# A change to a kernel

A Trainium2 kernel in raw Bass. Each change is traced through the code before it is run; then its result is given, and at the end why.

## The inputs

From the reference program:

~~~python
kernel_name = 'mk_adj_ffn_d1_adj_256_2352ec'
_drawn_inputs = setup_inputs
def setup_inputs(seed: int = 0):
    np.random.seed(seed)
    _w = jnp.asarray
    def _rec_inputs():
        import jax
        import jax.numpy as jnp
        _gk = jax.random.key(seed)
        x = -0.0005207 + 1.001 * jax.random.normal(jax.random.fold_in(_gk, 1), (64, 256, 256), jnp.float32)
        _a = jax.random.bernoulli(jax.random.fold_in(_gk, 2), 0.015625, (256, 256))
        adj = _a.astype(jnp.int32)
        return x, adj
    x, adj = _rec_inputs()
    def _L0_gnn_setup():
        import jax, jax.numpy as jnp
        import numpy as np
        B, N, IN_F = (8, 1024, 256)
        N_H, D_F = (4, 64)
        NEG_SLOPE = 0.2
        key = jax.random.key(seed)
        k1, k2, k3, k4 = jax.random.split(key, 4)
        h = jax.random.normal(k1, (B, N, IN_F), dtype=jnp.float32)
        adj = jax.random.randint(k2, (N, N), 0, 2, dtype=jnp.int32)
        W = jax.random.normal(k3, (IN_F, N_H * D_F), dtype=jnp.float32) * IN_F ** (-0.5)
        a = jax.random.normal(k4, (N_H, 2 * D_F), dtype=jnp.float32) * D_F ** (-0.5)
        return {'h': h, 'adj': adj, 'W': W, 'a': a}
    _L0_gnn_all = _L0_gnn_setup()
    _L0_gnn_in = {k: v for k, v in _L0_gnn_all.items() if k in ('W', 'a', )}
    del _L0_gnn_all
    def _L0_ffn_setup():
        import jax, jax.numpy as jnp
        import numpy as np
        C = 256
        EPS = 1e-05
        N_ITERS = 30
        def _layernorm(x, w, bias):
            mu = jnp.mean(x, axis=-1, keepdims=True)
            var = jnp.mean(jnp.square(x - mu), axis=-1, keepdims=True)
            return (x - mu) * jax.lax.rsqrt(var + EPS) * w + bias
        key = jax.random.key(seed)
        kx, kw, kb, klw, klb = jax.random.split(key, 5)
        x = jax.random.normal(kx, (8, 2048, C), dtype=jnp.float32)
        bound = 1.0 / np.sqrt(C)
        W = jax.random.uniform(kw, (C, C), minval=-bound, maxval=bound, dtype=jnp.float32)
        b = jax.random.uniform(kb, (C,), minval=-bound, maxval=bound, dtype=jnp.float32)
        ln_w = jnp.ones((C,), dtype=jnp.float32)
        ln_b = jnp.zeros((C,), dtype=jnp.float32)
        return {'x': x, 'ln_w': ln_w, 'ln_b': ln_b, 'W': W, 'b': b}
    _L0_ffn_all = _L0_ffn_setup()
    _L0_ffn_in = {k: v for k, v in _L0_ffn_all.items() if k in ('ln_w', 'ln_b', 'W', 'b', )}
    del _L0_ffn_all
    return {
        "x": x,
        "adj": adj,
        "L0_gnn_W": _L0_gnn_in["W"],
        "L0_gnn_a": _L0_gnn_in["a"],
        "L0_ffn_ln_w": _L0_ffn_in["ln_w"],
        "L0_ffn_ln_b": _L0_ffn_in["ln_b"],
        "L0_ffn_W": _L0_ffn_in["W"],
        "L0_ffn_b": _L0_ffn_in["b"],
    }
def setup_inputs(seed=0):
    import zlib
    import numpy as np
    out = dict(_drawn_inputs(seed))
    spreads = {'L0_ffn_ln_w': (1.0, 0.2), 'L0_ffn_ln_b': (0.0, 0.1)}
    factors = {}
    for name, (base, spread) in spreads.items():
        noise = np.random.default_rng([zlib.crc32(name.encode()), seed]).standard_normal(out[name].shape)
        drawn = base * np.exp(spread * noise) if base else spread * noise
        out[name] = jnp.asarray(drawn.astype(out[name].dtype))
    for name, factor in factors.items():
        out[name] = (out[name] * factor).astype(out[name].dtype)
    return out
~~~

## The kernel

This version passes the check below. Parts that the changes do not touch are left out, as marked.

~~~python
import concourse.bass as bass
import concourse.mybir as mybir
from contextlib import ExitStack
import numpy as np
F32 = mybir.dt.float32
F32R = mybir.dt.float32r
I32 = mybir.dt.int32
ALU = mybir.AluOpType
ACT = mybir.ActivationFunctionType
AX = mybir.AxisListType
P = 128
B, N, C = 64, 256, 256
HEADS, DH = 4, 64
NB = N // P
CB = C // P
EPS = 1e-5
SLOPE = 0.2
STEPS = 30
GAIN = 100.0
MASKED = -1e30
GBODY = 4
HBODY = NB * GBODY
HALVES = NB * B
SD = 2 * HEADS
# ... lines 25 to 41 stand in the diff
        slot(k, s - k * body, lambda l, s=s: 0 <= s - l < total)
    with eng.Fori(peeled, stop) as k:
        for j in range(body):
            slot(k, j, lambda l: True)
    for s in range(stop * body, total + high):
        slot(stop, s - stop * body, lambda l, s=s: 0 <= s - l < total)
def build(nc, x, adj, gnn_w, gnn_a, ln_w, ln_b, ffn_w, ffn_b, x1, out):
    ctx = ExitStack()
    with ctx:
        def sb(name, shape, dt=F32):
            return ctx.enter_context(nc.sbuf_tensor(name, shape, dt))
        def sem(name):
            return ctx.enter_context(nc.semaphore(name))
        ident = sb("ident", [P, P])
        avg = sb("avg", [P, P])
        exponent = sb("exponent", [P, 8])
        eps_t = sb("eps_t", [P, 8])
        gain_t = sb("gain_t", [P, 8])
# ... lines 60 to 62 left out
        adj_i = sb("adj_i", [P, NB, N], I32)
        mask = sb("mask", [P, NB, N])
        edge = sb("edge", [P, NB, N])
        has_edge = sb("has_edge", [P, NB])
        head_rows = sb("head_rows", [16, HEADS])
        w_raw = sb("w_raw", [P, CB, C])
# ... lines 69 to 74 stand in the diff
        b_bc = sb("b_bc", [P, C])
        c_sum = sb("c_sum", [P, C])
        c_bc = sb("c_bc", [P, C])
        xin = sb("xin", [P, 2, NB, C])
        xres = sb("xres", [P, 2, NB, C])
        g_st = sb("g_st", [P, 2, NB, 6])
        g_mv = sb("g_mv", [P, 2, NB, 2])
        g_ve = sb("g_ve", [P, 2, NB])
# ... lines 83 to 113 stand in the diff
        ps_e = ps[:, 3:5, :]
        ps_o = ps[:, 5, :]
        ps_et = ps[:, 6:8, :]
        s_in = sem("weights_loaded")
        s_id = sem("ident_ready")
        s_set = sem("setup_dve")
# ... lines 120 to 123 left out
        s_xres = [sem(f"xres_loaded{r}") for r in range(2)]
# ... lines 125 to 148 left out
        s_rcp = sem("rcp_ready")
        s_rn = sem("rnorm_ready")
        s_att = sem("att_ready")
        s_neg = sem("neg_ready")
# ... lines 153 to 165 stand in the diff
        f_g = sem("silu_done")
# ... lines 167 to 172 stand in the diff
        def graph(t, k, j):
# ... lines 174 to 180 stand in the diff
            sp.dma_start(a_bc[:], gnn_a.rearrange("h (two d) -> h two d", two=2).unsqueeze(0)
                         .to_broadcast([P, HEADS, 2, DH])).then_inc(s_in, 16)
            sp.dma_start(adj_i[:], adj.rearrange("(i p) j -> p i j", p=P)).then_inc(s_in, 16)
            sp.dma_start(w_raw[:], ffn_w.rearrange("(k p) c -> p k c", p=P)).then_inc(s_in, 16)
            sp.dma_start(b_bc[:], ffn_b.unsqueeze(0).to_broadcast([P, C])).then_inc(s_in, 16)
            sp.dma_start(lnw[:], ln_w.rearrange("(k p) -> p k", p=P),
                         allow_slow_non_contiguous=True).then_inc(s_in, 16)
# ... lines 188 to 200 stand in the diff
                if live(1):
                    g, r = j - 1, (j - 1) % 2
# ... lines 203 to 221 stand in the diff
            nc.gpsimd.memset(head_rows[:], 0.0).then_inc(s_id, 1)
            pool.wait_ge(s_id, 2)
            nc.gpsimd.affine_select(out=ident[:], in_=ident[:], compare_op=ALU.not_equal, fill=1.0, base=0,
                                    pattern=[[-1, P]], channel_multiplier=1).then_inc(s_id, 1)
            for q in range(4):
                pool.wait_ge(s_id, 3 + q)
                nc.gpsimd.affine_select(out=head_rows[:], in_=head_rows[:], compare_op=ALU.not_equal,
                                        fill=1.0, base=-HEADS * q, pattern=[[-1, HEADS]],
                                        channel_multiplier=1).then_inc(s_id, 1)
            nc.gpsimd.memset(exponent[:], -0.5).then_inc(s_id, 1)
            nc.gpsimd.memset(eps_t[:], EPS).then_inc(s_id, 1)
            nc.gpsimd.memset(gain_t[:], GAIN).then_inc(s_id, 1)
# ... lines 234 to 241 stand in the diff
                                            ALU.add).then_inc(s_gve, 1)
# ... lines 243 to 250 stand in the diff
                    for h in range(HEADS):
# ... lines 252 to 280 stand in the diff
            pe.wait_ge(s_in, 7 * 16)
            for a in range(CB):
                for k in range(CB):
                    last = nc.tensor.transpose(ps[:, 0, k * C + a * P:k * C + (a + 1) * P],
                                               w_raw[:, a, k * P:(k + 1) * P], ident[:])
            last.then_inc(s_wt, 1)
            pe.wait_ge(s_set, 3)
# ... lines 288 to 290 left out
            for k in range(CB):
                last = nc.tensor.matmul(ps[:, 2, 0:C], lnb_wide[:, k], w_t[:, k], start=(k == 0),
                                        stop=(k == CB - 1))
            last.then_inc(s_cv, 1)
# ... lines 295 to 302 stand in the diff
                    for c in range(CB):
                        for i in range(NB):
# ... lines 305 to 312 stand in the diff
                    for i in range(NB):
                        for c in range(CB):
# ... lines 315 to 322 stand in the diff
                    for i in range(NB):
                        for side in range(2):
                            last = nc.tensor.transpose(ps_t[0:16, side * N + i * P:side * N + (i + 1) * P],
                                                       sd[:, i, 4 * side:4 * side + 4], ident[:])
                    last.then_inc(s_lrp, 1)
                if live(1):
                    s, r = j - 1, (j - 1) % 2
                    pe.wait_ge(s_exp, k * HBODY + s + 1)
                    freed(pe, s_et, k * HBODY + s)
                    for h in range(HEADS):
                        for jb in range(NB):
                            col = (h % 2) * N + jb * P
# ... lines 335 to 337 left out
                if live(2):
                    s = j - 2
                    r, i, g4 = s % 2, s % NB, (s // NB) % GBODY
                    pe.wait_ge(s_et, k * HBODY + s + 1)
# ... lines 342 to 348 left out
                if live(-1):
# ... lines 350 to 352 left out
                    pe.wait_ge(s_rh, k * GBODY + g + 1)
                    freed(pe, s_ttr, k * HBODY + s)
                    for h in range(HEADS):
                        last = nc.tensor.matmul(ps_e[:, h // 2, (h % 2) * N:(h % 2 + 1) * N],
# ... lines 357 to 407 stand in the diff
                    freed(act, s_lrp, k * GBODY + g)
# ... lines 409 to 416 stand in the diff
                    freed(act, s_rh, k * GBODY + g - 1)
                    nc.scalar.activation(lr[:, r], ps_t[0:16].rearrange("p (a n) -> p a n", a=2),
                                         ACT.Copy).then_inc(s_lr, 1)
                if live(1):
                    s, r = j - 1, (j - 1) % 2
                    act.wait_ge(s_te, k * HBODY + s + 1)
                    freed(act, s_o, k * HBODY + s - 1)
                    nc.scalar.activation(ets[:, r].rearrange("p (a h) i n -> p a (h i n)", a=2), ps_et[:],
                                         ACT.Copy).then_inc(s_et, 1)
                if live(0):
                    s, r = j, j % 2
                    act.wait_ge(s_l, k * HBODY + s + 1)
                    act.wait_ge(s_nmx, k * HBODY + s + 1)
                    freed(act, s_rcp, k * HBODY + s - 3)
                    for h in range(HEADS):
# ... lines 432 to 469 stand in the diff
            done = [0]
            def step(ins):
                done[0] += 1
                ins.then_inc(s_set, 1)
                return done[0]
            dve.wait_ge(s_wt, 1)
            step(V.tensor_copy(w_t[:], ps[:, 0].rearrange("p (k c) -> p k c", k=CB)))
            dve.wait_ge(s_set, 1)
            for k in range(CB):
                last = V.tensor_scalar(w_s[:, k], w_t[:, k], lnw[:, k:k + 1], GAIN, ALU.mult, ALU.mult)
            step(last)
            dve.wait_ge(s_id, 11)
            for k in range(CB):
                last = V.tensor_scalar(lnb_wide[:, k], avg[:], 0.0, lnb[:, k:k + 1], ALU.mult, ALU.add)
            step(last)
# ... lines 485 to 491 stand in the diff
            step(V.tensor_scalar(c_bc[:], c_sum[:], GAIN, None, ALU.mult))
            for k in range(CB):
                for side in range(2):
                    n = step(V.tensor_tensor(prod[:], gw[:, k, 0:C].rearrange("p (h d) -> p h d", h=HEADS),
                                             a_bc[:, :, side], ALU.mult))
                    dve.wait_ge(s_set, n)
                    n = step(V.tensor_reduce(gw[:, k, C + HEADS * side:C + HEADS * (side + 1)], prod[:], AX.X,
                                             ALU.add))
                    dve.wait_ge(s_set, n)
            step(V.tensor_scalar(mask[:], adj_i[:], 0.0, MASKED, ALU.is_equal, ALU.mult))
            n = step(V.tensor_scalar(edge[:], adj_i[:], 0.0, None, ALU.not_equal))
            dve.wait_ge(s_set, n)
# ... lines 504 to 506 left out
            def slot(k, j, live):
                first = isinstance(k, int) and k == 0
                g0, h0 = k * GBODY, k * HBODY
                if live(0):
                    s, r = j, j % 2
                    dve.wait_ge(s_e, h0 + s + 1)
                    freed(dve, s_te, h0 + s - 1)
                    freed(dve, s_mxl, h0 + s - 1)
                    dve.sem_inc(passed["dve"], 1)
                    for h in range(HEADS):
                        last = V.tensor_tensor_reduce(out=em[:, r, h],
                                                      in0=ps_e[:, h // 2, (h % 2) * N:(h % 2 + 1) * N],
                                                      in1=mask[:, s % NB], scale=1.0, scalar=-3e38,
                                                      op0=ALU.add, op1=ALU.max, accum_out=mx[:, r, h:h + 1])
                    last.then_inc(s_ttr, 1)
                if live(3):
                    s = j - 3
# ... lines 524 to 530 stand in the diff
                                    ALU.mult).then_inc(s_att, 1)
                if live(0):
                    s, r = j, j % 2
                    dve.wait_ge(s_ttr, h0 + s + 1)
                    V.scalar_tensor_tensor(mxl[:, r], mx[:, r], SLOPE, mx[:, r], ALU.mult,
                                           ALU.max).then_inc(s_mxl, 1)
                    V.scalar_tensor_tensor(em[:, r].rearrange("p h n -> p (h n)"),
                                           em[:, r].rearrange("p h n -> p (h n)"), SLOPE,
                                           em[:, r].rearrange("p h n -> p (h n)"), ALU.mult,
                                           ALU.max).then_inc(s_l, 1)
# ... lines 541 to 562 stand in the diff
                    for i in range(NB):
                        last = V.bn_stats(g_st[:, r, i], xin[:, r, i])
                    last.then_inc(s_gbn, 1)
                    dve.wait_ge(s_gbn, g0 + g + 1)
                    dve.sem_inc(passed["dve"], 1)
# ... lines 568 to 575 stand in the diff
                    for i in range(NB):
# ... lines 577 to 584 stand in the diff
                                    sd[:, :, 0:8:6], ALU.subtract).then_inc(s_sdl, 1)
                if live(1):
                    s = j - 1
                    dve.wait_ge(s_exp, h0 + s + 1)
                    freed(dve, s_rn, h0 + s - 1)
                    V.reciprocal(rcp[:, s % 2], rs[:, s % 4]).then_inc(s_rcp, 1)
                    dve.wait_ge(s_rcp, h0 + s + 1)
                    freed(dve, s_att, h0 + s - 3)
                    V.tensor_scalar(rnorm[:, s % 4], rcp[:, s % 2], has_edge[:, s % NB:s % NB + 1], None,
                                    ALU.mult).then_inc(s_rn, 1)
                if live(7) and j % 2 == 1:
# ... lines 596 to 652 stand in the diff
    nc = bacc.Bacc("TRN2", target_bir_lowering=False, num_devices=1)
    names = ["x", "adj", "L0_gnn_W", "L0_gnn_a", "L0_ffn_ln_w", "L0_ffn_ln_b", "L0_ffn_W", "L0_ffn_b"]
    arrays, args = {}, []
# ... lines 656 to 661 left out
    x1 = nc.dram_tensor("x1_scratch", (ROWS, C), F32, kind="Internal").ap()
# ... lines 663 to 666 left out
~~~

## The check

Each version is built for the chip and then run in the instruction-level simulator with its race detector on. The run must end, and the outputs must be finite and agree with the reference within bounds. A version can fail by a data race, a semaphore race, a deadlock, NaN or inf, wrong values, a read of memory that it has not written, or a refusal by the build. The simulator fills memory that was never written with NaN and refuses most reads of bytes that still belong to an earlier tile.

## Change 1, to the kernel above

~~~diff
--- before.py
+++ after.py
@@ -25,17 +25,17 @@
 UT = 4
 UNITS = 8
 UF = UT * C
+HT = UT // 2
 ROWS = B * N
 BATCHES = ROWS // (P * UT * UNITS)
-SLOTS = STEPS * UNITS
-NORMS = SLOTS + UNITS
-SETUP_STEPS = 3 + 3 + 4 * CB + 4
+SLOTS = BATCHES * STEPS * UNITS
+SETUP_STEPS = 3 + 5 + 4 * CB + 4
 def freed(eng, sem, count):
     if not (isinstance(count, int) and count <= 0):
         eng.wait_ge(sem, count)
 def scan_slots(eng, total, body, lags, slot, peeled=1):
     low, high = min(lags), max(lags)
-    assert high <= body
+    assert high <= peeled * body
     stop = (total + low) // body if low < 0 else total // body
     for s in range(low, peeled * body):
         k = max(s, 0) // body
@@ -69,6 +69,8 @@
         w_t = sb("w_t", [P, CB, C])
         w_s = sb("w_s", [P, CB, C])
         w_c = sb("w_c", [P, CB, C])
+        w_hi = sb("w_hi", [P, CB, C], F32R)
+        w_lo = sb("w_lo", [P, CB, C], F32R)
         lnw = sb("lnw", [P, CB])
         lnb = sb("lnb", [P, CB])
         lnb_wide = sb("lnb_wide", [P, CB, P])
@@ -83,31 +85,40 @@
         g_rstd = sb("g_rstd", [P, 2, NB])
         hn = sb("hn", [P, 2, NB, C])
         hnt = sb("hnt", [P, 2, CB, N])
-        wh = sb("wh", [P, GBODY, NB, C])
         sd = sb("sd", [P, NB, 8, 4])
         lr = sb("lr", [16, 2, 2, N], F32R)
         rh = sb("rh", [16, 2, HEADS, N], F32R)
-        em = sb("em", [P, 2, HEADS, N])
         mx = sb("mx", [P, 2, HEADS])
         mxl = sb("mxl", [P, 2, HEADS])
         nmx = sb("nmx", [P, 2, HEADS])
         rs = sb("rs", [P, 4, HEADS])
         rcp = sb("rcp", [P, 2, HEADS])
         rnorm = sb("rnorm", [P, 4, HEADS])
-        ets = sb("ets", [P, 2, HEADS, NB, P])
-        att = sb("att", [P, GBODY, NB, C])
         neg = sb("neg", [P, 2, NB, C])
-        x1_sb = sb("x1_sb", [P, UNITS, UF])
+        x_st = sb("x_st", [P, 2, NB, 6])
+        x_mv2 = sb("x_mv2", [P, 2, NB, 2])
+        x_ve = sb("x_ve", [P, 2, NB])
+        x_rs = sb("x_rs", [P, 2, NB])
+        x_mv = sb("x_mv", [P, HALVES, 2])
+        x_rstd = sb("x_rstd", [P, HALVES])
+        x1_sb = sb("x1_sb", [P, 2, UNITS, UF])
         st = sb("st", [P, UNITS, UT, 6])
         mv = sb("mv", [P, UNITS, UT, 2])
         ve = sb("ve", [P, UNITS, UT])
         rstd = sb("rstd", [P, UNITS, UT])
-        rstd_g = sb("rstd_g", [P, UNITS, UT])
         state = sb("state", [P, UNITS, UF])
+        flat = state[:, :, :].rearrange("p u f -> p (u f)")
+        Q = UNITS * UF // 4
+        wh = flat[:, 0:Q].rearrange("p (g i c) -> p g i c", g=GBODY, i=NB)
+        em = flat[:, Q:2 * Q].rearrange("p (r h n) -> p r h n", r=2, h=HEADS)
+        ets = flat[:, 2 * Q:3 * Q].rearrange("p (r h i n) -> p r h i n", r=2, h=HEADS, i=NB)
+        att = flat[:, 3 * Q:4 * Q].rearrange("p (g i c) -> p g i c", g=GBODY, i=NB)
         TR = 4
         th = sb("th", [P, TR, UF])
         GR = 4
-        gts = sb("gts", [P, GR, CB, UT * P])
+        g_f = sb("g_f", [P, GR, CB, HT * P])
+        g_hi = sb("g_hi", [P, GR, CB, HT * P], F32R)
+        g_lo = sb("g_lo", [P, GR, CB, HT * P], F32R)
         ps = ctx.enter_context(nc.psum_tensor("ps", [P, 8, 512], F32))
         ps_t = ps[:, 0, :]
         ps_wh = ps[:, 1:3, 0:C + SD]
@@ -153,13 +164,19 @@
         s_ex = sem("elu_exp")
         s_el = sem("elu_sum")
         s_x1 = sem("x1_ready")
+        s_xbn = sem("x1_bn")
+        s_xmv = sem("x1_meanvar")
+        s_xve = sem("x1_ve")
+        s_xmc = sem("x1_mean_copied")
+        s_xrs = sem("x1_rstd")
+        s_xrg = sem("x1_rstd_gain")
         f_ld = [sem(f"f_loaded{u}") for u in range(UNITS)]
         f_st = [sem(f"f_stored{u}") for u in range(UNITS)]
         f_bn = sem("f_bn")
         f_mv = sem("f_meanvar")
         f_ve = sem("f_ve")
         f_rs = sem("f_rstd")
-        f_rg = sem("f_rstd_gain")
+        f_lo = sem("g_lo_ready")
         f_z = sem("state_ready")
         f_t = sem("tanh_done")
         f_u = sem("sum_done")
@@ -167,6 +184,7 @@
         f_tp = sem("g_transposed")
         f_tc = sem("gt_copied")
         f_mm = sem("product_done")
+        f_end = sem("last_state")
         f_out = sem("out_ready")
         passed = {e: sem(f"passed_{e}") for e in ("sp", "dve")}
         block = ctx.enter_context(nc.Block())
@@ -174,7 +192,9 @@
             g = k * GBODY + j
             return t.rearrange("(g i p) c -> g p i c", i=NB, p=P)[g]
         def unit(t, b, u):
-            return t.rearrange("(b u p t) c -> b u p (t c)", u=UNITS, p=P, t=UT)[b, u]
+            return t.rearrange("(b u t p) c -> b u p t c", u=UNITS, p=P, t=UT)[b, u]
+        def tiles(t, buf, u):
+            return t[:, buf, u].rearrange("p (t c) -> p t c", t=UT)
         @block.sync
         def _(sp):
             sp.dma_start(gw[:, :, 0:C], gnn_w.rearrange("(k p) c -> p k c", p=P)).then_inc(s_in, 16)
@@ -188,13 +208,15 @@
             sp.dma_start(lnb[:], ln_b.rearrange("(k p) -> p k", p=P),
                          allow_slow_non_contiguous=True).then_inc(s_in, 16)
             def slot(k, j, live):
-                if live(-6):
-                    g, r = j + 6, j % 2
+                if live(-7):
+                    g, r = j + 7, (j + 7) % 2
                     freed(sp, s_hn, k * GBODY + g - 1)
                     sp.sem_inc(passed["sp"], 1)
                     sp.dma_start(xin[:, r], graph(x, k, g)).then_inc(s_xin[r], 16)
                 if live(0):
                     g, r = j, j % 2
+                    freed(sp, s_xmv, k * GBODY + g - 1)
+                    sp.sem_inc(passed["sp"], 1)
                     freed(sp, s_x1st[r], 16 * (2 * k + g // 2))
                     sp.sem_inc(passed["sp"], 1)
                     sp.dma_start(xres[:, r], graph(x, k, g)).then_inc(s_xres[r], 16)
@@ -203,19 +225,21 @@
                     sp.wait_ge(s_x1, k * GBODY + g + 1)
                     sp.sem_inc(passed["sp"], 1)
                     sp.dma_start(graph(x1, k, g), xres[:, r]).then_inc(s_x1st[r], 16)
-            scan_slots(sp, B, GBODY, (-6, 0, 1), slot, peeled=2)
+            scan_slots(sp, B, GBODY, (-7, 0, 1), slot, peeled=2)
             for r in range(2):
                 sp.wait_ge(s_x1st[r], 16 * (B // 2))
-            with sp.Fori(0, BATCHES) as b:
-                for u in range(UNITS):
-                    sp.dma_start(x1_sb[:, u], unit(x1, b, u)).then_inc(f_ld[u], 16)
-                for u in range(UNITS):
-                    sp.wait_ge(f_out, b * UNITS + u + 1)
-                    sp.sem_inc(passed["sp"], 1)
-                    sp.dma_start(unit(out, b, u), x1_sb[:, u]).then_inc(f_st[u], 16)
-                for u in range(UNITS):
-                    sp.wait_ge(f_st[u], b * 16 + 16)
-                    sp.sem_inc(passed["sp"], 1)
+            for b in range(BATCHES + 1):
+                if b < BATCHES:
+                    for u in range(UNITS):
+                        if b >= 2:
+                            sp.wait_ge(f_st[u], 16 * (b - 1))
+                        sp.dma_start(tiles(x1_sb, b % 2, u), unit(x1, b, u)).then_inc(f_ld[u], 16)
+                if b >= 1:
+                    for u in range(UNITS):
+                        sp.wait_ge(f_out, (b - 1) * UNITS + u + 1)
+                        sp.dma_start(unit(out, b - 1, u), tiles(x1_sb, (b - 1) % 2, u)).then_inc(f_st[u], 16)
+            for u in range(UNITS):
+                sp.wait_ge(f_st[u], 16 * BATCHES)
         @block.gpsimd
         def _(pool):
             nc.gpsimd.memset(ident[:], 0.0).then_inc(s_id, 1)
@@ -234,8 +258,8 @@
             nc.gpsimd.memset(avg[:], 1.0 / C).then_inc(s_id, 1)
             pool.wait_ge(s_id, 11)
             def slot(k, j, live):
-                if live(-6) and j % 2 == 0:
-                    g = (j + 6) // 2
+                if live(-7) and j % 2 == 1:
+                    g = (j + 7) // 2
                     r = g % 2
                     pool.wait_ge(s_gmv, k * GBODY + g + 1)
                     nc.gpsimd.tensor_tensor(g_ve[:, r], g_mv[:, r, :, 1], eps_t[:, 0:NB],
@@ -243,8 +267,26 @@
                     pool.wait_ge(s_gve, k * GBODY + g + 1)
                     nc.gpsimd.tensor_tensor(g_rstd[:, r], g_ve[:, r], exponent[:, 0:NB],
                                             ALU.pow).then_inc(s_grs, 1)
-                if live(-1) and j % 2 == 1:
-                    g = (j + 1) // 2
+                if live(6) and j % 2 == 0:
+                    g = (j - 6) // 2
+                    r = g % 2
+                    pool.wait_ge(s_neg, k * GBODY + g + 1)
+                    pool.wait_ge(s_xres[r], 16 * (2 * k + g // 2 + 1))
+                    nc.gpsimd.tensor_tensor(xres[:, r], xres[:, r], neg[:, r], ALU.add).then_inc(s_el, 1)
+                if live(8) and j % 2 == 0:
+                    g = (j - 8) // 2
+                    r = g % 2
+                    pool.wait_ge(s_xmv, k * GBODY + g + 1)
+                    nc.gpsimd.tensor_tensor(x_ve[:, r], x_mv2[:, r, :, 1], eps_t[:, 0:NB],
+                                            ALU.add).then_inc(s_xve, 1)
+                    pool.wait_ge(s_xve, k * GBODY + g + 1)
+                    nc.gpsimd.tensor_tensor(x_rs[:, r], x_ve[:, r], exponent[:, 0:NB],
+                                            ALU.pow).then_inc(s_xrs, 1)
+                    pool.wait_ge(s_xrs, k * GBODY + g + 1)
+                    nc.gpsimd.tensor_tensor(x_rstd[:, bass.ds(k * HBODY + 2 * g, NB)], x_rs[:, r],
+                                            gain_t[:, 0:NB], ALU.mult).then_inc(s_xrg, 1)
+                if live(-2) and j % 2 == 0:
+                    g = (j + 2) // 2
                     r = g % 2
                     pool.wait_ge(s_lr, k * GBODY + g + 1)
                     freed(pool, s_e, k * HBODY + 2 * g - 2)
@@ -252,29 +294,20 @@
                         last = nc.gpsimd.tensor_tensor(rh[:, r, h], lr[:, r, 1].bitcast(F32),
                                                        head_rows[:, h:h + 1].to_broadcast([16, N]), ALU.mult)
                     last.then_inc(s_rh, 1)
-            scan_slots(pool, HALVES, HBODY, (-6, -1), slot, peeled=2)
-            with pool.Fori(0, BATCHES) as b:
-                n0 = b * NORMS
-                s0 = b * SLOTS
-                def power(n, u):
+            scan_slots(pool, HALVES, HBODY, (-7, -2, 6, 8), slot, peeled=2)
+            def slot(k, j, live):
+                if live(0):
+                    u = j % UNITS
+                    pool.wait_ge(f_t, k * UNITS + j + 1)
+                    nc.gpsimd.tensor_tensor(state[:, u], state[:, u], th[:, j % TR], ALU.add).then_inc(f_u, 1)
+                if live(2):
+                    n, u = k * UNITS + j - 2, (j - 2) % UNITS
                     pool.wait_ge(f_mv, n + 1)
                     nc.gpsimd.tensor_tensor(ve[:, u], mv[:, u, :, 1], eps_t[:, 0:UT], ALU.add).then_inc(f_ve, 1)
                     pool.wait_ge(f_ve, n + 1)
                     nc.gpsimd.tensor_tensor(rstd[:, u], ve[:, u], exponent[:, 0:UT],
                                             ALU.pow).then_inc(f_rs, 1)
-                for u in range(UNITS):
-                    power(n0 + u, u)
-                    pool.wait_ge(f_rs, n0 + u + 1)
-                    nc.gpsimd.tensor_tensor(rstd_g[:, u], rstd[:, u], gain_t[:, 0:UT], ALU.mult).then_inc(f_rg, 1)
-                def slot(k, j, live):
-                    if live(0):
-                        u = j % UNITS
-                        pool.wait_ge(f_t, s0 + k * UNITS + j + 1)
-                        nc.gpsimd.tensor_tensor(state[:, u], state[:, u], th[:, j % TR],
-                                                ALU.add).then_inc(f_u, 1)
-                    if live(2):
-                        power(n0 + UNITS + k * UNITS + j - 2, (j - 2) % UNITS)
-                scan_slots(pool, SLOTS, UNITS, (0, 2), slot)
+            scan_slots(pool, SLOTS, UNITS, (0, 2), slot)
         @block.tensor
         def _(pe):
             pe.wait_ge(s_id, 11)
@@ -295,8 +328,8 @@
             pe.wait_ge(s_set, SETUP_STEPS)
             def slot(k, j, live):
                 first = isinstance(k, int) and k == 0
-                if live(-4) and j % 2 == 0:
-                    g = (j + 4) // 2
+                if live(-5) and j % 2 == 1:
+                    g = (j + 5) // 2
                     r = g % 2
                     pe.wait_ge(s_hn, k * GBODY + g + 1)
                     freed(pe, s_lr, k * GBODY + g - 1)
@@ -305,8 +338,8 @@
                             last = nc.tensor.transpose(ps_t[:, c * N + i * P:c * N + (i + 1) * P],
                                                        hn[:, r, i, c * P:(c + 1) * P], ident[:])
                     last.then_inc(s_hnp, 1)
-                if live(-3) and j % 2 == 1:
-                    g = (j + 3) // 2
+                if live(-4) and j % 2 == 0:
+                    g = (j + 4) // 2
                     r = g % 2
                     pe.wait_ge(s_hnt, k * GBODY + g + 1)
                     freed(pe, s_sdl, k * GBODY + g)
@@ -315,8 +348,8 @@
                             last = nc.tensor.matmul(ps_wh[:, i], hnt[:, r, c, i * P:(i + 1) * P], gw[:, c],
                                                     start=(c == 0), stop=(c == CB - 1))
                     last.then_inc(s_wh, 1)
-                if live(-1) and j % 2 == 1:
-                    g = (j + 1) // 2
+                if live(-2) and j % 2 == 0:
+                    g = (j + 2) // 2
                     pe.wait_ge(s_sdl, k * GBODY + g + 1)
                     if not (isinstance(k, int) and k * GBODY + g + 2 > B):
                         pe.wait_ge(s_hnt, k * GBODY + g + 2)
@@ -357,51 +390,50 @@
                                                 lr[:, r, 0, i * P:(i + 1) * P], rh[:, r, h],
                                                 start=True, stop=True)
                     last.then_inc(s_e, 1)
-            scan_slots(pe, HALVES, HBODY, (-4, -3, -2, -1, 1, 2), slot, peeled=2)
-            with pe.Fori(0, BATCHES) as b:
-                s0 = b * SLOTS
-                n0 = b * NORMS
-                def slot(k, j, live):
-                    first = isinstance(k, int) and k == 0
-                    m0 = s0 + k * UNITS
-                    if live(1):
-                        m = j - 1
-                        q = (m % 2) * 2
-                        pe.wait_ge(f_g, m0 + m + 1)
-                        if not (first and m < 2):
-                            pe.wait_ge(f_tc, m0 + m - 1)
+            scan_slots(pe, HALVES, HBODY, (-5, -4, -2, -1, 1, 2), slot, peeled=2)
+            def slot(k, j, live):
+                m0 = k * UNITS
+                if live(1):
+                    m = j - 1
+                    q = (m % 2) * 2
+                    pe.wait_ge(f_g, m0 + m + 1)
+                    freed(pe, f_lo, m0 + m - 1)
+                    for c in range(CB):
+                        for t in range(UT):
+                            last = nc.tensor.transpose(ps[:, q + c, t * P:(t + 1) * P],
+                                                       state[:, m % UNITS, t * C + c * P:t * C + (c + 1) * P],
+                                                       ident[:])
+                    last.then_inc(f_tp, 1)
+                if live(3):
+                    m = j - 3
+                    q, r = 4 + (m % 2) * 2, m % GR
+                    pe.wait_ge(f_tc, m0 + m + 1)
+                    freed(pe, f_z, m0 + UNITS + m - 1 if not (isinstance(k, int) and m0 + m < 2) else 0)
+                    for t in range(HT):
                         for c in range(CB):
-                            for t in range(UT):
-                                last = nc.tensor.transpose(ps[:, q + c, t * P:(t + 1) * P],
-                                                           state[:, m % UNITS, t * C + c * P:t * C + (c + 1) * P],
-                                                           ident[:])
-                        last.then_inc(f_tp, 1)
-                    if live(3):
-                        m = j - 3
-                        q = 4 + (m % 2) * 2
-                        pe.wait_ge(f_tc, m0 + m + 1)
-                        if not (first and m < 2):
-                            pe.wait_ge(f_z, n0 + k * UNITS + UNITS + m - 1)
-                        for t in range(UT):
-                            for c in range(CB):
-                                last = nc.tensor.matmul(ps[:, q + t // 2, (t % 2) * C:(t % 2 + 1) * C],
-                                                        gts[:, m % GR, c, t * P:(t + 1) * P], w_c[:, c],
-                                                        start=(c == 0), stop=(c == CB - 1))
-                        last.then_inc(f_mm, 1)
-                scan_slots(pe, SLOTS, UNITS, (1, 3), slot)
+                            nc.tensor.matmul(ps[:, q + 1, t * C:(t + 1) * C], g_f[:, r, c, t * P:(t + 1) * P],
+                                             w_c[:, c], start=(c == 0), stop=(c == CB - 1))
+                    pe.wait_ge(f_lo, m0 + m + 1)
+                    for t in range(HT):
+                        parts = [(g, w, c) for c in range(CB) for g, w in ((g_hi, w_hi), (g_hi, w_lo), (g_lo, w_hi))]
+                        for n, (g, w, c) in enumerate(parts):
+                            last = nc.tensor.matmul(ps[:, q, t * C:(t + 1) * C], g[:, r, c, t * P:(t + 1) * P],
+                                                    w[:, c], start=(n == 0), stop=(n == len(parts) - 1))
+                    last.then_inc(f_mm, 1)
+            scan_slots(pe, SLOTS, UNITS, (1, 3), slot)
         @block.scalar
         def _(act):
             def slot(k, j, live):
                 first = isinstance(k, int) and k == 0
-                if live(-4) and j % 2 == 0:
-                    g = (j + 4) // 2
+                if live(-5) and j % 2 == 1:
+                    g = (j + 5) // 2
                     r = g % 2
                     act.wait_ge(s_hnp, k * GBODY + g + 1)
                     freed(act, s_wh, k * GBODY + g - 1)
                     nc.scalar.activation(hnt[:, r], ps_t.rearrange("p (c n) -> p c n", c=CB),
                                          ACT.Copy).then_inc(s_hnt, 1)
-                if live(-2) and j % 2 == 0:
-                    g = (j + 2) // 2
+                if live(-3) and j % 2 == 1:
+                    g = (j + 3) // 2
                     act.wait_ge(s_wh, k * GBODY + g + 1)
                     freed(act, s_o, k * HBODY + 2 * (g - GBODY) + 2)
                     nc.scalar.activation(wh[:, g % GBODY], ps_wh[:, :, 0:C], ACT.Copy).then_inc(s_whc, 1)
@@ -409,8 +441,8 @@
                     nc.scalar.activation(sd[:, :, 0:8:6].bitcast(F32R),
                                          ps_wh[:, :, C:C + SD].rearrange("p i (a h) -> p i a h", a=2),
                                          ACT.Copy).then_inc(s_sdh, 1)
-                if live(-1) and j % 2 == 1:
-                    g = (j + 1) // 2
+                if live(-2) and j % 2 == 0:
+                    g = (j + 2) // 2
                     r = g % 2
                     act.wait_ge(s_lrp, k * GBODY + g + 1)
                     freed(act, s_e, k * HBODY + 2 * g - 2)
@@ -432,38 +464,34 @@
                         last = nc.scalar.activation(em[:, r, h], em[:, r, h], ACT.Exp, bias=nmx[:, r, h:h + 1],
                                                     accum_out=rs[:, s % 4, h:h + 1])
                     last.then_inc(s_exp, 1)
-                if live(6) and j % 2 == 0:
-                    g = (j - 6) // 2
-                    r = g % 2
-                    act.wait_ge(s_neg, k * GBODY + g + 1)
-                    nc.scalar.activation(neg[:, r], neg[:, r], ACT.Exp).then_inc(s_ex, 1)
-            scan_slots(act, HALVES, HBODY, (-4, -2, -1, 0, 1, 6), slot, peeled=2)
-            with act.Fori(0, BATCHES) as b:
-                s0 = b * SLOTS
-                n0 = b * NORMS
-                def slot(k, j, live):
-                    first = isinstance(k, int) and k == 0
-                    m0 = s0 + k * UNITS
-                    if live(2):
-                        m = j - 2
-                        q = (m % 2) * 2
-                        act.wait_ge(f_tp, m0 + m + 1)
-                        if not (first and m < GR):
-                            act.wait_ge(f_mm, m0 + m - GR + 1)
-                        nc.scalar.activation(gts[:, m % GR], ps[:, q:q + 2], ACT.Copy).then_inc(f_tc, 1)
-                    if live(1):
-                        m = j - 1
-                        act.wait_ge(f_u, m0 + m + 1)
-                        nc.scalar.activation(state[:, m % UNITS], state[:, m % UNITS], ACT.Silu,
-                                             scale=1.0 / GAIN).then_inc(f_g, 1)
-                    if live(0):
-                        m = j
-                        act.wait_ge(f_z, n0 + k * UNITS + m + 1)
-                        if not (first and m < TR):
-                            act.wait_ge(f_u, m0 + m - TR + 1)
-                        nc.scalar.activation(th[:, m % TR], state[:, m % UNITS], ACT.Tanh,
-                                             scale=1.0 / GAIN).then_inc(f_t, 1)
-                scan_slots(act, SLOTS, UNITS, (0, 1, 2), slot)
+                if live(5) and j % 2 == 1:
+                    g = (j - 5) // 2
+                    r = g % 2
+                    act.wait_ge(s_att, k * HBODY + 2 * g + 2)
+                    freed(act, s_x1, k * GBODY + g - 1)
+                    nc.scalar.activation(neg[:, r], att[:, g % GBODY], ACT.Exp).then_inc(s_ex, 1)
+            scan_slots(act, HALVES, HBODY, (-5, -3, -2, 0, 1, 5), slot, peeled=2)
+            def slot(k, j, live):
+                m0 = k * UNITS
+                if live(2):
+                    m = j - 2
+                    q, r = (m % 2) * 2, m % GR
+                    act.wait_ge(f_tp, m0 + m + 1)
+                    freed(act, f_mm, m0 + m - GR + 1)
+                    nc.scalar.activation(g_hi[:, r], ps[:, q:q + 2, 0:HT * P], ACT.Copy)
+                    nc.scalar.activation(g_f[:, r], ps[:, q:q + 2, HT * P:UT * P], ACT.Copy).then_inc(f_tc, 1)
+                if live(1):
+                    m = j - 1
+                    act.wait_ge(f_u, m0 + m + 1)
+                    nc.scalar.activation(state[:, m % UNITS], state[:, m % UNITS], ACT.Silu,
+                                         scale=1.0 / GAIN).then_inc(f_g, 1)
+                if live(0):
+                    m = j
+                    act.wait_ge(f_z, m0 + m + 1)
+                    freed(act, f_u, m0 + m - TR + 1)
+                    nc.scalar.activation(th[:, m % TR], state[:, m % UNITS], ACT.Tanh,
+                                         scale=1.0 / GAIN).then_inc(f_t, 1)
+            scan_slots(act, SLOTS, UNITS, (0, 1, 2), slot)
         @block.vector
         def _(dve):
             V = nc.vector
@@ -485,7 +513,11 @@
             dve.wait_ge(s_cm, 1)
             for k in range(CB):
                 last = V.tensor_tensor(w_c[:, k], w_s[:, k], ps[:, 1, 0:C], ALU.subtract)
-            step(last)
+            n = step(last)
+            dve.wait_ge(s_set, n)
+            n = step(V.tensor_copy(w_hi[:], w_c[:]))
+            dve.wait_ge(s_set, n)
+            step(V.tensor_tensor(w_lo[:], w_c[:], w_hi[:].bitcast(F32), ALU.subtract))
             dve.wait_ge(s_cv, 1)
             n = step(V.tensor_tensor(c_sum[:], ps[:, 2, 0:C], b_bc[:], ALU.add))
             dve.wait_ge(s_set, n)
@@ -524,7 +556,7 @@
                     i, g4 = s % NB, (s // NB) % GBODY
                     dve.wait_ge(s_o, h0 + s + 1)
                     dve.wait_ge(s_rn, h0 + s + 1)
-                    freed(dve, s_el, g0 + s // NB - GBODY + 1)
+                    freed(dve, s_x1, g0 + s // NB - GBODY + 1)
                     V.tensor_tensor(att[:, g4, i].rearrange("p (h d) -> p h d", h=HEADS),
                                     ps_o[:, i * C:(i + 1) * C].rearrange("p (h d) -> p h d", h=HEADS),
                                     rnorm[:, s % 4].unsqueeze(2).to_broadcast([P, HEADS, DH]),
@@ -541,22 +573,13 @@
                     dve.wait_ge(s_mxl, h0 + s + 1)
                     freed(dve, s_exp, h0 + s - 1)
                     V.tensor_scalar(nmx[:, r], mxl[:, r], -1.0, None, ALU.mult).then_inc(s_nmx, 1)
-                if live(7) and j % 2 == 1:
-                    g = (j - 7) // 2
+                if live(6) and j % 2 == 0:
+                    g = (j - 6) // 2
                     r = g % 2
                     dve.wait_ge(s_ex, g0 + g + 1)
-                    V.scalar_tensor_tensor(neg[:, r].rearrange("p i c -> p (i c)"),
-                                           att[:, g % GBODY].rearrange("p i c -> p (i c)"), 0.0,
-                                           neg[:, r].rearrange("p i c -> p (i c)"), ALU.max,
-                                           ALU.add).then_inc(s_el, 1)
-                if live(4) and j % 2 == 0:
-                    g = (j - 4) // 2
-                    r = g % 2
-                    dve.wait_ge(s_att, h0 + 2 * g + 2)
-                    freed(dve, s_x1, g0 + g - 1)
-                    V.tensor_scalar(neg[:, r], att[:, g % GBODY], 0.0, None, ALU.min).then_inc(s_neg, 1)
-                if live(-6) and j % 2 == 0:
-                    g = (j + 6) // 2
+                    V.tensor_scalar(neg[:, r], neg[:, r], 1.0, -1.0, ALU.min, ALU.add).then_inc(s_neg, 1)
+                if live(-7) and j % 2 == 1:
+                    g = (j + 7) // 2
                     r = g % 2
                     dve.wait_ge(s_xin[r], 16 * (2 * k + g // 2 + 1))
                     freed(dve, s_hn, g0 + g - 1)
@@ -568,8 +591,8 @@
                     for i in range(NB):
                         last = V.bn_aggr(g_mv[:, r, i], g_st[:, r, i])
                     last.then_inc(s_gmv, 1)
-                if live(-5) and j % 2 == 1:
-                    g = (j + 5) // 2
+                if live(-6) and j % 2 == 0:
+                    g = (j + 6) // 2
                     r = g % 2
                     dve.wait_ge(s_grs, g0 + g + 1)
                     freed(dve, s_hnp, g0 + g - 1)
@@ -577,8 +600,8 @@
                         last = V.tensor_scalar(hn[:, r, i], xin[:, r, i], g_mv[:, r, i, 0:1],
                                                g_rstd[:, r, i:i + 1], ALU.subtract, ALU.mult)
                     last.then_inc(s_hn, 1)
-                if live(-2) and j % 2 == 0:
-                    g = (j + 2) // 2
+                if live(-3) and j % 2 == 1:
+                    g = (j + 3) // 2
                     dve.wait_ge(s_sdh, g0 + g + 1)
                     V.tensor_tensor(sd[:, :, 1:8:6].bitcast(F32R),
                                     ps_wh[:, :, C:C + SD].rearrange("p i (a h) -> p i a h", a=2),
@@ -596,57 +619,97 @@
                     g = (j - 7) // 2
                     r = g % 2
                     dve.wait_ge(s_el, g0 + g + 1)
-                    dve.wait_ge(s_xres[r], 16 * (2 * k + g // 2 + 1))
                     V.scalar_tensor_tensor(xres[:, r].rearrange("p i c -> p (i c)"),
-                                           neg[:, r].rearrange("p i c -> p (i c)"), -1.0,
-                                           xres[:, r].rearrange("p i c -> p (i c)"), ALU.add,
+                                           att[:, g % GBODY].rearrange("p i c -> p (i c)"), 0.0,
+                                           xres[:, r].rearrange("p i c -> p (i c)"), ALU.max,
                                            ALU.add).then_inc(s_x1, 1)
-            scan_slots(dve, HALVES, HBODY, (-6, -5, -2, 0, 1, 3, 4, 7), slot, peeled=2)
-            with dve.Fori(0, BATCHES) as b:
-                n0 = b * NORMS
-                s0 = b * SLOTS
-                def stats(n, u, src):
-                    for t in range(UT):
-                        last = V.bn_stats(st[:, u, t], src[:, u, t * C:(t + 1) * C])
-                    last.then_inc(f_bn, 1)
-                    dve.wait_ge(f_bn, n + 1)
+                if live(8) and j % 2 == 0:
+                    g = (j - 8) // 2
+                    r = g % 2
+                    dve.wait_ge(s_x1, g0 + g + 1)
+                    freed(dve, s_xmv, g0 + g - 1)
+                    for i in range(NB):
+                        last = V.bn_stats(x_st[:, r, i], xres[:, r, i])
+                    last.then_inc(s_xbn, 1)
+                    dve.wait_ge(s_xbn, g0 + g + 1)
+                    freed(dve, s_xve, g0 + g - 1)
+                    freed(dve, s_xmc, g0 + g - 1)
                     dve.sem_inc(passed["dve"], 1)
-                    for t in range(UT):
-                        last = V.bn_aggr(mv[:, u, t], st[:, u, t])
-                    last.then_inc(f_mv, 1)
-                def normalise(u):
-                    dve.wait_ge(f_rg, b * UNITS + u + 1)
-                    for t in range(UT):
-                        last = V.tensor_scalar(state[:, u, t * C:(t + 1) * C], x1_sb[:, u, t * C:(t + 1) * C],
-                                               mv[:, u, t, 0:1], rstd_g[:, u, t:t + 1], ALU.subtract, ALU.mult)
-                    last.then_inc(f_z, 1)
-                for u in range(UNITS):
-                    dve.wait_ge(f_ld[u], b * 16 + 16)
-                    stats(n0 + u, u, x1_sb)
-                    if u >= 1:
-                        normalise(u - 1)
-                normalise(UNITS - 1)
-                def slot(k, j, live):
-                    m0 = s0 + k * UNITS
-                    if live(4):
-                        m = j - 4
-                        u, q = m % UNITS, 4 + (m % 2) * 2
-                        dve.wait_ge(f_mm, m0 + m + 1)
-                        dve.wait_ge(f_rs, n0 + k * UNITS + UNITS + m + 1)
-                        for t in range(UT):
-                            last = V.scalar_tensor_tensor(state[:, u, t * C:(t + 1) * C],
-                                                          ps[:, q + t // 2, (t % 2) * C:(t % 2 + 1) * C],
-                                                          rstd[:, u, t:t + 1], c_bc[:], ALU.mult, ALU.add)
-                        last.then_inc(f_z, 1)
-                    if live(1):
-                        m = j - 1
-                        dve.wait_ge(f_g, m0 + m + 1)
-                        stats(n0 + UNITS + k * UNITS + m, m % UNITS, state)
-                scan_slots(dve, SLOTS, UNITS, (1, 4), slot)
-                for u in range(UNITS):
-                    dve.wait_ge(f_z, n0 + SLOTS + u + 1)
-                    V.scalar_tensor_tensor(x1_sb[:, u], state[:, u], 1.0 / GAIN, x1_sb[:, u], ALU.mult,
-                                           ALU.add).then_inc(f_out, 1)
+                    for i in range(NB):
+                        last = V.bn_aggr(x_mv2[:, r, i], x_st[:, r, i])
+                    last.then_inc(s_xmv, 1)
+                    dve.wait_ge(s_xmv, g0 + g + 1)
+                    V.tensor_copy(x_mv[:, bass.ds(k * HBODY + 2 * g, NB)], x_mv2[:, r]).then_inc(s_xmc, 1)
+            scan_slots(dve, HALVES, HBODY, (-7, -6, -3, 0, 1, 3, 6, 7, 8), slot, peeled=2)
+            def normalise(b, u):
+                dve.wait_ge(f_ld[u], 16 * (b + 1))
+                for t in range(UT):
+                    tile = (b * UNITS + u) * UT + t
+                    last = V.tensor_scalar(state[:, u, t * C:(t + 1) * C], x1_sb[:, b % 2, u, t * C:(t + 1) * C],
+                                           x_mv[:, tile, 0:1], x_rstd[:, tile:tile + 1], ALU.subtract, ALU.mult)
+                last.then_inc(f_z, 1)
+            def rest(m0, m):
+                q, r = (m % 2) * 2, m % GR
+                dve.wait_ge(f_tc, m0 + m + 1)
+                freed(dve, f_mm, m0 + m - GR + 1)
+                V.tensor_tensor(g_lo[:, r], ps[:, q:q + 2, 0:HT * P], g_hi[:, r].bitcast(F32),
+                                ALU.subtract).then_inc(f_lo, 1)
+            def stats(m0, m):
+                u = m % UNITS
+                dve.wait_ge(f_g, m0 + m + 1)
+                for t in range(UT):
+                    last = V.bn_stats(st[:, u, t], state[:, u, t * C:(t + 1) * C])
+                last.then_inc(f_bn, 1)
+                dve.wait_ge(f_bn, m0 + m + 1)
+                dve.sem_inc(passed["dve"], 1)
+                for t in range(UT):
+                    last = V.bn_aggr(mv[:, u, t], st[:, u, t])
+                last.then_inc(f_mv, 1)
+            def next_state(m0, m):
+                u, q = m % UNITS, 4 + (m % 2) * 2
+                dve.wait_ge(f_mm, m0 + m + 1)
+                dve.wait_ge(f_rs, m0 + m + 1)
+                for t in range(UT):
+                    bank, col = divmod((t + HT) % UT, HT)
+                    last = V.scalar_tensor_tensor(state[:, u, ((t + HT) % UT) * C:((t + HT) % UT + 1) * C],
+                                                  ps[:, q + bank, col * C:(col + 1) * C],
+                                                  rstd[:, u, (t + HT) % UT:(t + HT) % UT + 1], c_bc[:],
+                                                  ALU.mult, ALU.add)
+                return last
+            dve.wait_ge(s_xrg, B)
+            dve.wait_ge(s_xmc, B)
+            for u in range(UNITS):
+                normalise(0, u)
+            stats(0, 0)
+            rest(0, 0)
+            stats(0, 1)
+            rest(0, 1)
+            stats(0, 2)
+            for b in range(BATCHES):
+                def step_of_all(k, last_step):
+                    for u in range(UNITS):
+                        z = next_state(k * UNITS, u)
+                        if not last_step:
+                            z.then_inc(f_z, 1)
+                        else:
+                            z.then_inc(f_end, 1)
+                            dve.wait_ge(f_end, b * UNITS + u + 1)
+                            V.scalar_tensor_tensor(x1_sb[:, b % 2, u], state[:, u], 1.0 / GAIN,
+                                                   x1_sb[:, b % 2, u], ALU.mult, ALU.add).then_inc(f_out, 1)
+                            if b + 1 < BATCHES:
+                                dve.wait_ge(f_out, b * UNITS + u + 1)
+                                normalise(b + 1, u)
+                        if not (isinstance(k, int) and k * UNITS + u + 2 >= SLOTS):
+                            rest(k * UNITS, u + 2)
+                        if not (isinstance(k, int) and k * UNITS + u + 3 >= SLOTS):
+                            stats(k * UNITS, u + 3)
+                first = b * STEPS
+                if b == 0:
+                    step_of_all(0, False)
+                    first = 1
+                with dve.Fori(first, (b + 1) * STEPS - 1) as k:
+                    step_of_all(k, False)
+                step_of_all((b + 1) * STEPS - 1, True)
 def kernel(**inputs):
     import concourse.bacc as bacc
     from concourse.bass_utils import run_bass_kernel_spmd
~~~

### Trace

1. Hunks in order.
   - Constants: HT=2, BATCHES=16384/4096=4, SLOTS=4·30·8=960, SETUP_STEPS up by 2, and a looser lag assertion.
   - Buffers: `w_hi`, `w_lo`, `g_f`, `g_hi`, `g_lo` and the x1 statistics are new. `x1_sb` is doubled. `wh`, `em`, `ets`, `att` become quarters of `state`.
   - Semaphores: s_x*, `f_lo`, `f_end` are new; `f_rg` goes.
   - SP: xin lag -7, an extra `s_xmv` wait, and an unrolled batch loop on `f_ld`, `f_st`, `f_out`.
   - Pool: shifted lags, the ELU add, x1 rstd, one scan over 960 slots.
   - PE: shifted lags and split products in banks 4-7.
   - ACT: shifted lags, Exp straight from `att`, hi and plain copies of the transposes.
   - DVE: `w_hi`/`w_lo`, ELU rearranged, x1 statistics, `rest`, and a per-batch loop with a special last step.

2. Space. Large items in KiB: x1_sb 64, state 32, th 16, three g buffers 24, five graph buffers 20, lr and rh 12, six weight arrays 12. That is 180. Adjacency arrays, gw, bias rows, a_bc, prod and small items bring it to about 200. The growth over the passing version is near 14 KiB, and the total stays under the roughly 208 KiB that is usable.

3. Setup count. The steps after the first three are w_c, w_hi, w_lo, c_sum, c_bc: five, matching `3 + 5 + 4 * CB + 4`. `w_lo` waits for `w_hi` through `dve.wait_ge(s_set, n)`, and PE waits for SETUP_STEPS before reading either. Both matmul operands in each hi/lo product are F32R, so no product mixes dtypes.

4. Do the shifted graph lags still close? hnp(g) is at PE slot 2g-5, hnt(g) at ACT 2g-5, wh(g) at PE 2g-4, sd at 2g-3, lrp(g) at PE 2g-2. Everything before E moved by one slot together. lrp(g) waits for hnt(g+1), made at slot 2g-3. In the tail k=15, `k * GBODY + g + 2 > B` drops that wait for the last graph. No wait points forward.

5. xres. SP slot g waits for xmv(g-2), produced in DVE slot 2g+4, while Pool first needs xres(g) in slot 2g+6. SP also waits there for hn(g+5), DVE slot 2g+4. For lag 8 at k=1, j=0: g=-4, so k·4+g=0, and `bass.ds(k * HBODY + 2 * g, NB)` starts at 0. The chain Exp → s_ex → s_neg → s_el → s_x1 → statistics orders `neg` and `xres`.

6. Could `normalise(0, u)` overwrite an aliased quarter of `state` that is still read? `dve.wait_ge(s_xmc, B)` follows s_x1 of graph 63. That follows its Exp read of `att`, and `att` followed s_o, hence the PE reads of `ets` and `wh` and the earlier reads of `em`. The alias is closed by this chain.

7. The SP batch loop, run by hand. At b=0, eight loads go out, each `.then_inc(f_ld[u], 16)`, and the `if b >= 1` part is skipped. At b=1, `if b >= 2` is false, so unit 0 of batch 1 is loaded at once, into the other buffer but with `.then_inc(f_ld[0], 16)` again. No wait stands between the two.

8. Is `f_ld[0]` then unambiguous at its wait? `normalise(0, 0)` does `dve.wait_ge(f_ld[u], 16 * (b + 1))`, a wait for 16, while up to 32 can be arriving from two DMAs. The Trainium skill's DMA page says DMAs are not ordered by sharing a queue, and that two in flight on one semaphore can meet a wait before the first has landed, since each engine's +1 counts alone. Eight increments of batch 1 can stand in for eight missing from batch 0. The consumer wait does not hold SP back, because SP passes no wait between the two loads. This is a semaphore race on all eight units, and the data read behind it is unprotected too.

9. Later loads: b=2 waits for `f_st[u]` ≥ 16, hence f_out of batch 0. That increment precedes `normalise(1, u)`, but SP has by then waited for f_out ≥ 8, so for units 0-6 batch 1's load has been waited for when batch 2's load shares the semaphore. Stores differ: batches 2 and 3 may overlap on `f_st[u]`, but the only wait after that is the total, 64.

10. FFN hand-offs. `rest(m)` reads ps banks 0-3 after f_tc and frees them by f_lo; PE's transpose m waits `f_lo` m-1, which covers user m-2. The two ACT copies precede f_tc, whose increment rides on the second; the Trainium skill describes ACT's queue as strict FIFO. `g_lo` is guarded by f_mm at m-3, four buffers back. Both hold.

11. `f_z` by count. `normalise(0, ·)` gives 8. Each of batches 0-2 gives 29·8 states plus 8 from `normalise(b + 1, u)`, 240 each. Batch 3 gives 232, because its last step increments `f_end` and has no next batch. The total is 8+720+232=960.

12. Does PE ask for more? Its product wait is global slot + UNITS - 1. At slot 952 it is 959, at 953 it is 960, and at 954 it is 961. In `pe` this is k=119, m=2, and nothing lifts the wait outside the first two slots. The count never passes 960.

13. Following that: DVE reaches next_state for slot 954 and waits for `f_mm` ≥ 955, which PE has not given. In earlier batches the normalise of the next batch supplied the missing counts; in the last batch nothing does. PE and DVE would stop there, so the last units of the last batch would not finish.

14. ACT's own final wait is f_z ≥ 960 at slot 959, which is met, so the shortage concerns PE alone.

15. Ranking. Two faults stand. The `f_z` shortage stops any run that gets as far as slot 954 of 960. The `f_ld` ambiguity is built into the issue order on every schedule and is met at the first `normalise`, before any FFN step. With the race detector on, the forecast is a semaphore race on `f_ld`; if the detector were to accept same-queue loads as ordered, the run would end in the hang instead.

Verdict before the run: it fails with a semaphore race (chance of passing: 2 in 100).

### Result

The version failed with a semaphore race.

~~~text
SemaphoreRace: DVE (I-4791) waits for semaphore $148 f_loaded0 >= 16, which can be met by SP (I-346) (incremented it to 16) and also by SP (I-354) (incremented it to 32): on hardware the wait may pass after either.
~~~

## Trying a fix

Step 8 found it. DVE (I-4791) is the wait in `normalise(0, 0)`; SP (I-346) and (I-354), eight instructions apart, load unit 0 of batches 0 and 1. Each `f_ld[u]` load must follow the previous one's landing. Steps 12 and 13 found the missing `f_z` counts, mended too.

~~~diff
--- before.py
+++ after.py
@@ -232,4 +232,6 @@
                 if b < BATCHES:
                     for u in range(UNITS):
+                        if b >= 1:
+                            sp.wait_ge(f_ld[u], 16 * b)
                         if b >= 2:
                             sp.wait_ge(f_st[u], 16 * (b - 1))
@@ -693,6 +695,7 @@
                             z.then_inc(f_z, 1)
                         else:
-                            z.then_inc(f_end, 1)
-                            dve.wait_ge(f_end, b * UNITS + u + 1)
+                            end, count = (f_end, b * UNITS) if b + 1 < BATCHES else (f_z, SLOTS)
+                            z.then_inc(end, 1)
+                            dve.wait_ge(end, count + u + 1)
                             V.scalar_tensor_tensor(x1_sb[:, b % 2, u], state[:, u], 1.0 / GAIN,
                                                    x1_sb[:, b % 2, u], ALU.mult, ALU.add).then_inc(f_out, 1)
~~~

A load of batch b is now issued only after `f_ld[u]` reached 16·b, so its increments follow all those that an earlier wait counts. The double buffer stays. In the last batch `f_z` starts its last step at 960 and climbs to 968; PE asks for at most 966. No buffer or semaphore is added. The remaining risk is a fault in the graph part or in numerics that the first stop hid. Chance of passing: 82 in 100.

The patched version passed the check.

The run confirms that the two hunks together pass; neither was run alone, and the patched version was not run on a chip. The patch cures the fault. "Each `f_ld[u]` load must follow the previous one's landing" is too strong: a second set of semaphores, chosen by `b % 2` at the load and in `normalise`, with the wait there for `16 * (b // 2 + 1)`, would also do. The patch gives up having one unit's loads for two consecutive batches in flight together; the double buffer stays.

## Why change 1 failed

A wait for 16 proves that a load has landed only if no later load can supply some of those counts. The skill's DMA page gives the chip's reason: the counts come from engines that finish independently. It reports stale reads on trn2 from this sharing in one test program, so a run on a chip could read stale data here.

Before the change SP ended each trip with `sp.wait_ge(f_st[u], b * 16 + 16)`, so the next load followed the previous read.

The trace in hindsight. The forecast of the trace was right; steps 7 and 8 decided it.

The hang of steps 11 to 13 was never run by itself: the race came first, and the one patch mended both. The count bears it out, since PE's product for slot 954 needs 954 + 7 = 961. In the patched version the last step of the last batch increments `f_z` in place of `f_end`, and DVE waits there for `SLOTS + u + 1`, from 961 up.

Step 10's reliance on FIFO order for the two ACT copies stands in the patched version too; the simulator accepts it, which settles nothing about the chip.

To carry over. When loads become double-buffered, check that the semaphore is doubled as well, or that each load is ordered after the landing of the one before it or after the wait that counts that landing: for each wait, list every DMA on its semaphore that the wait does not count and that is ordered neither after the wait nor after the landings it counts. When a loop's last trip is special, recount each semaphore to the final waiter.
